# A change to a kernel

A Trainium2 kernel in raw Bass. Each change is traced through the code before it is run; then its result is given, and at the end why.

## The inputs

From the reference program:

~~~python
kernel_name = 'mk_gnn_preln_d4_gnn_r32_34ef06'
~~~

The reference program's inputs, by name, type and shape:

~~~text
x: float32 [3125, 256]
src: int32 [53125]
dst: int32 [53125]
edge_attr_4: float32 [53125, 4]
edge_attr_64: float32 [53125, 64]
L0_gnn_gamma: float32 [256]
L0_gnn_beta: float32 [256]
L0_gnn_W1: float32 [256, 256]
L0_gnn_a_src1: float32 [4, 64]
L0_gnn_a_dst1: float32 [4, 64]
L0_gnn_b1: float32 [256]
L0_gnn_W2: float32 [256, 256]
L0_gnn_a_src2: float32 [8, 32]
L0_gnn_a_dst2: float32 [8, 32]
L0_gnn_b2: float32 [256]
L0_gnn_Wu: float32 [512, 256]
L0_gnn_bu: float32 [256]
L1_gnn_mlp_w: float32 [5, 512, 256]
L1_gnn_mlp_b: float32 [5, 256]
L1_gnn_ew1: float32 [5, 1, 128]
L1_gnn_ew2: float32 [5, 3, 128]
L1_gnn_bn_g: float32 [5, 256]
L1_gnn_bn_b: float32 [5, 256]
L2_gnn_W: float32 [256, 256]
L2_gnn_b: float32 [256]
L3_gnn_W1: float32 [256, 576]
L3_gnn_b1: float32 [256]
L3_gnn_W2: float32 [256, 256]
L3_gnn_b2: float32 [256]
L3_gnn_W_ih: float32 [768, 256]
L3_gnn_b_ih: float32 [768]
L3_gnn_W_hh: float32 [768, 256]
L3_gnn_b_hh: float32 [768]
~~~

## The kernel

This version passes the check below. Parts that the changes do not touch are left out, as marked.

~~~python
from contextlib import ExitStack
import numpy as np
import concourse.bass as bass
from concourse import mybir
F32 = mybir.dt.float32
F16 = mybir.dt.float16
BF16 = mybir.dt.bfloat16
I32 = mybir.dt.int32
U32 = mybir.dt.uint32
ALU = mybir.AluOpType
ACT = mybir.ActivationFunctionType
AX = mybir.AxisListType
ET = mybir.EngineType
P = 128
# ... lines 15 to 21 left out
U = 4
GR = 128
NB = 4
S = GR * NB
GROUPS = S // U
CHX = CH + U
SL = 440
assert SL >= CH + NT - 1 and S >= CH + NT - 1 + NT * (U - 1) - (U - 1) and GROUPS % 4 == 0
# ... lines 30 to 33 left out
WD = 10
WC = WD * NT
CS = 6
CT = GROUPS * CS
# ... lines 38 to 43 stand in the diff
assert KP * KB == CH and WC <= AT and WIDE + WD <= AT and CT % 2 == 0 and CT // 2 <= 512
assert CT >= CH + -(-NP // WD) and (CT - CH + 1) * WD <= PITCH and 4096 * TENTH < 2 ** 24
HJ = 425
HP = E // HJ
HB = 17
HW = 16
HD = 512
# ... lines 51 to 59 left out
RJ = 13
# ... lines 61 to 66 left out
NC = NP // W
# ... lines 68 to 81 left out
    def did(self, instruction):
        instruction.then_inc(self.semaphore, 1)
        self.n += 1
        return self.n
    def need(self, n):
        self.engine.wait_ge(self.semaphore, self.base + n)
    def link(self, instruction):
        self.need(self.did(instruction))
# ... lines 90 to 104 left out
def column(ap, k):
    return ap[:, bass.ds(k, 1)]
def read_registers(nc, table, at, count, engine, top):
    _, values = nc.values_load_multi_w_load_instructions(
        table[0:1, bass.ds(at, count)], engines=[engine], min_val=0, max_val=top,
        skip_runtime_bounds_check_because="the table is clamped to this range when it is made")
    return values
def program(nc, a, out):
    top = ExitStack()
    with top:
        def sb(name, shape, dt, ctx=top):
            return ctx.enter_context(nc.sbuf_tensor(name, shape, dt))
        def ps(name, shape, dt, ctx):
            return ctx.enter_context(nc.psum_tensor(name, shape, dt))
# ... lines 119 to 126 left out
        def is_first(j):
            return isinstance(j, int) and j == 0
# ... lines 129 to 136 left out
        ident16 = sb("ident16", [P, P], F16)
# ... lines 138 to 142 left out
        group_table = sb("group_table", [1, GROUPS], I32)
        by_src_table = sb("by_src_table", [1, SL], I32)
        by_src_first = sb("by_src_first", [P, SL], F32)
        edge_place = sb("edge_place", [P, EJ], I32)
        src_step = sb("src_step", [P, S], I32)
# ... lines 148 to 157 left out
        early = top.enter_context(ExitStack())
        waits_passed = sem("waits_passed", True)
        blank = sb("blank", [P, BLANK, REC], I32, early)
        blank_ready = sem("blank_ready", True)
        blank_out = sem("blank_out", True)
        src_raw = sb("src_raw", [KP, KB, P], I32, early)
        dst_raw = sb("dst_raw", [KP, KB, P], I32, early)
        next_raw = sb("next_raw", [KP, KB], I32, early)
        key_step = sb("key_step", [P, CT], F32, early)
# ... lines 167 to 173 stand in the diff
        own_tile = sb("own_tile", [P, EJ], F32, early)
        run_place = sb("run_place", [P, EJ], F32, early)
        place_sum = sb("place_sum", [P, EJ], F32, early)
        offset = sb("offset", [P, GROUPS // 4], F32, early)
        src_all = sb("src_all", [P, EJ], I32, early)
# ... lines 179 to 181 left out
        last_step = sb("last_step", [P, S], F32, early)
        attr4_step = sb("attr4_step", [P, S, 4], F32, early)
        step_dram = dram("step_dram", [S], I32)
# ... lines 185 to 187 left out
        rec_dram = dram("rec_dram", [(SL + U) * P, REC], I32)
# ... lines 189 to 195 left out
        with ExitStack() as ctx:
            iota_i = sb("iota_i", [P, P], I32, ctx)
            pidx_i = sb("pidx_i", [P, 1], I32, ctx)
            iota_made, iota_order = sem("iota_made"), sem("iota_order")
            with nc.Block() as block:
# ... lines 201 to 214 left out
                def _(dve):
# ... lines 216 to 222 left out
                    o.did(nc.vector.tensor_scalar(ident16[:], iota_row[:], pidx[:, 0:1], None, ALU.is_equal))
# ... lines 224 to 256 left out
        def norm_scales(name, source, load=None, clear=None):
            with nc.Block() as block:
                made = []
                if load is not None:
# ... lines 261 to 263 left out
                def _(dve):
                    made.extend(norm_vector(dve, name, source))
                @block.scalar
                def _(act):
                    norm_root(act, *made)
# ... lines 269 to 280 left out
        with ExitStack() as ctx:
            col = sb("col", [NT, 8], F32, ctx)
            col_i = sb("col_i", [NT, 4], I32, ctx)
# ... lines 284 to 289 left out
            step_i = sb("step_i", [GR, NB], I32, ctx)
# ... lines 291 to 295 left out
            chunk_i = sb("chunk_i", [GR, NB], I32, ctx)
            table_i = sb("table_i", [GR, NB], I32, ctx)
            srcrow = sb("srcrow", [GR, NB, P], I32, ctx)
            dstrow = sb("dstrow", [GR, NB, P], I32, ctx)
# ... lines 300 to 307 left out
            hi_row = sb("hi_row", [KP, KB, P], I32, ctx)
            step_no = flat_acc[0:KP, 22 * ROW:22 * ROW + CT]
            step_no_i = flat_acc[0:KP, 22 * ROW + CT:22 * ROW + 2 * CT].bitcast(I32)
            iota_key_i = sb("iota_key_i", [P, NT, WD], I32, ctx)
            chunk_no = sb("chunk_no", [KP, 3, KB], F32, ctx)
            from_i = sb("from_i", [KP, 2, KB], I32, ctx)
# ... lines 314 to 317 left out
            edge_i = sb("edge_i", [P, EJ], I32, ctx)
# ... lines 319 to 322 left out
            bound_i = sb("bound_i", [BOUNDS, 1], I32, ctx)
            bound_row = sb("bound_row", [BOUNDS, P], I32, ctx)
# ... lines 325 to 331 left out
            node_i = sb("node_i", [P, NT], I32, ctx)
            node_rows = acc[:, 8:8 + NT // 4 + 1, 0:4 * P].bitcast(I32)
# ... lines 334 to 340 left out
            tile_i = sb("tile_i", [NT, 1], I32, ctx)
            steps_bc = sb("steps_bc", [NT, P], F32, ctx)
            iota_s = sb("iota_s", [NT, SL], I32, ctx)
            passed = sb("passed", [NT, SL], F32, ctx)
            sums = ps("c_sums", [P, 512], F32, ctx)
            first_all = ps("c_first_all", [P, 512], F32, ctx)
# ... lines 347 to 349 left out
            few = ps("few", [P, 512], F32, ctx)
            turned = [ps(f"turned{i}", [P, 512], F32, ctx) for i in range(4)]
# ... lines 352 to 363 left out
            with nc.Block() as block:
                @block.gpsimd
                def _(pool):
# ... lines 367 to 370 left out
                    nc.gpsimd.iota(iota_key_i[:], pattern=[[1, NT], [NT, WD]], base=0, channel_multiplier=0).then_inc(iotas_made, 1)
# ... lines 372 to 376 left out
                    for b in range(NB):
                        for rows, name in ((srcrow[:, b, :], "src"), (dstrow[:, b, :], "dst"),
                                           (attrrow[:, b].rearrange("p e c -> p (e c)"), "attr4")):
                            table = a[name].rearrange("(c e) -> c e", c=CHX) if name != "attr4" else \
                                a[name].rearrange("(c e) f -> c (e f)", c=CHX)
                            nc.gpsimd.indirect_dma_start(
                                rows, None, table, bass.IndirectOffsetOnAxis(ap=chunk_i[:, b:b + 1].bitcast(U32), axis=0)
# ... lines 384 to 390 left out
                def _(pe):
# ... lines 392 to 405 left out
                    for rows, step_scale in ((key_row, minus), (lo_row, None), (None, ones)):
                        for v in range(2):
                            if n >= 4:
                                pe.wait_ge(key_taken, n - 3)
                            parts = range(1) if rows is None else range(P)
                            target = turned[n % 4][0:len(parts), 0:half]
                            for b in range(KB):
                                t = nc.tensor.matmul(target, chunk_no[:, 2, b:b + 1] if rows is None else rows[:, b, :],
                                                     chunk_sel[:, b, v * half:(v + 1) * half], start=(b == 0),
                                                     stop=(b == KB - 1 and step_scale is None))
                            if step_scale is not None:
# ... lines 417 to 466 left out
                def _(dve):
# ... lines 468 to 474 left out
                    o.did(TS(bound[:, 0:1], pidx[0:BOUNDS], float(P), None, ALU.mult))
                    o.did(TS(node_f[:], iota_row[:, 0:NT], float(P), pidx[:, 0:1], ALU.mult, ALU.add))
# ... lines 477 to 489 left out
                    o.did(TS(last_one[:], iota_row[0:1, :], float(P - 1), None, ALU.is_equal))
                    o.did(nc.vector.memset(node_start[:, NT:], float(E)))
# ... lines 492 to 494 left out
                    o.link(nc.vector.scalar_tensor_tensor(bound[:, 2:3], bound[:, 2:3], float(P), bound[:, 3:4], ALU.mult, ALU.add))
# ... lines 496 to 509 left out
                    o.link(TS(col[:, CHUNKS:CHUNKS + 1], col[:, CHUNKS:CHUNKS + 1], float(U - 1), None, ALU.add))
# ... lines 511 to 513 left out
                    o.link(TS(chunks_bc[:], ones[0:NT, :], col[:, CHUNKS:CHUNKS + 1], float(U), ALU.mult, ALU.mult))
# ... lines 515 to 528 left out
                    o.link(TS(chunk_f[:], chunk_f[:], float(CHX - 1), None, ALU.min))
                    o.did(TS(tile_c[:], tile_f[:], float(NT - 1), None, ALU.min))
                    o.did(TS(tile_off[:], tile_f[:], float(P), None, ALU.mult))
# ... lines 532 to 550 left out
                    s.link(TS(own_tile[:], edge_f[:], float(E), float(P), ALU.is_ge, ALU.mult))
                    s.link(TT(src_tile[:], src_tile[:], own_tile[:], ALU.add))
                    s.did(TS(place_sum[:], edge_f[:], float(SL * P - E + 1), None, ALU.add))
                    s.link(TS(own_tile[:], edge_f[:], float(E), None, ALU.is_ge))
# ... lines 555 to 569 left out
                    k.did(TS(number, iota_row[0:KP, 0:KB], float(KP), pidx[0:KP, 0:1], ALU.mult, ALU.add))
                    k.did(TS(from_i[:, 0, :], dst_raw[:, :, 0], float(TENTH), None, ALU.mult))
                    k.link(TS(from_i[:, 1, :], next_raw[:], float(TENTH), None, ALU.mult))
                    k.did(nc.vector.scalar_tensor_tensor(key_row, dst_raw[:], float(NT), hi_row[:], ALU.mult, ALU.add))
                    k.did(nc.vector.scalar_tensor_tensor(lo_row, hi_row[:], -float(P), src_raw[:], ALU.mult, ALU.add))
                    k.did(TS(number_wc, number, float(WC), None, ALU.mult))
# ... lines 576 to 581 left out
                    k.did(nc.vector.memset(minus[:], -float(WC)))
# ... lines 583 to 593 left out
                    s.link(TS(tile_n[:, 0:1], sums[0:NT, 32:33], float(P - 1), None, ALU.add))
# ... lines 595 to 607 left out
                    s.link(nc.vector.scalar_tensor_tensor(node_start[:, 0:NT], node_n[:, 1, :], float(P), node_n[:, 2, :], ALU.mult, ALU.add))
# ... lines 609 to 612 left out
                    s.did(nc.vector.scalar_tensor_tensor(offset[:, 0:NT], sums[:, 64:64 + NT], float(P), offset[:, 0:NT], ALU.mult, ALU.add))
# ... lines 614 to 636 left out
                    TS(by_src_first[:], first_all[:, 0:SL], float(P), None, ALU.mult)
                    TS(by_src_table[:], first_all[0:1, 0:SL], float(NT - 1), None, ALU.min)
                @block.scalar
                def _(act):
# ... lines 641 to 651 left out
                    for n in range(6):
                        at = slice(n % 2 * (CT // 2), (n % 2 + 1) * (CT // 2))
                        act.wait_ge(turned_ready, n + 1)
                        nc.scalar.copy((key_step, lo_step, window)[n // 2][:, at], turned[n % 4][0:(P, P, 1)[n // 2], 0:CT // 2]).then_inc(key_taken, 1)
                    norm_root(act, *norms[1])
        with ExitStack() as ctx:
# ... lines 658 to 661 left out
            bias_rep = sem("bias_rep")
            zs = sb("zs", [P, 2, D], F32, ctx)
            zT = sb("zT", [P, 2, 2, P], F32, ctx)
            dsmall = sb("dsmall", [P, 2, NT], F32, ctx)
# ... lines 666 to 671 stand in the diff
            p_zT = [ps(f"p_zT{i}", [P, 2, P], F32, ctx) for i in range(2)]
            p_h = [ps(f"p_h{i}", [P, HD], F32, ctx) for i in range(2)]
            p_s = [ps(f"p_s{i}", [P, 2 * HW], F32, ctx) for i in range(2)]
            p_b = ps("p_b", [1, 1024], F32, ctx)
            w_order, w_ready, bias_mm, bias_sb = sem("w_order"), sem("w_ready"), sem("bias_mm"), sem("bias_sb")
            dvar, droot = sem("dvar"), sem("droot")
            with nc.Block() as block:
                @block.vector
                def _(dve):
                    o = Order(dve, w_order)
                    dve.wait_ge(w_in, 160)
                    for k in range(2):
                        for n in range(2):
# ... lines 685 to 687 left out
                            at = HD + n * HW
                            o.did(nc.vector.tensor_copy(wall[:, k, at:at + 8].rearrange("p (h o) -> p h o", o=2),
                                                        score_w[:, k, n, 0:4].unsqueeze(2).broadcast_to([P, 4, 2])))
                            o.link(nc.vector.tensor_copy(wall[:, k, at + 8:at + 16], score_w[:, k, n, 4:12]))
# ... lines 692 to 710 left out
                def _(pool):
                    o = Order(pool, table_order)
                    TT, TS, STT = nc.gpsimd.tensor_tensor, nc.gpsimd.tensor_scalar, nc.gpsimd.scalar_tensor_tensor
                    by_step = window[:].rearrange("o (b i) -> o b i", i=CS)
# ... lines 715 to 727 stand in the diff
                    o.link(TT(place_f[:], place_f[:], side_f[:], ALU.add))
                    o.did(nc.gpsimd.tensor_copy(take_table[:], place_f[:]))
# ... lines 730 to 736 stand in the diff
                def _(act):
                    act.wait_ge(dvar, 1)
                    nc.scalar.activation(dinv[:], dsmall[:, 1, :], ACT.Sqrt).then_inc(droot, 1)
# ... lines 740 to 809 left out
        def rounds(engine, work):
            for k in range(4):
                work(k, k, 0)
            with engine.Fori(1, GROUPS // 4 - 1) as i:
                for k in range(4):
                    work(i * 4 + k, k, i)
            for k in range(4):
                work(GROUPS - 4 + k, k, GROUPS // 4 - 1)
        def within(j, ahead):
            return not isinstance(j, int) or j + ahead < GROUPS
        with ExitStack() as ctx:
# ... lines 821 to 823 left out
            with ExitStack() as inner:
                idx = [sb(f"idx{r}", [P, U], I32, inner) for r in range(4)]
# ... lines 826 to 835 left out
                lo_hot = [sb(f"lo_hot{q}", [P, CS, P], BF16, inner) for q in range(2)]
                key_hot = [sb(f"key_hot{q}", [P, CS, WC], BF16, inner) for q in range(2)]
                nothing = sb("nothing", [P, HALVES], F16, inner)
# ... lines 839 to 841 left out
                found = sb("found", [P, U, HW], F32, inner)
                best = sb("best", [P, HW], F32, inner)
                fall = [sb(f"fall{q}", [P, HW], F32, inner) for q in range(2)]
# ... lines 845 to 850 stand in the diff
                p_node = ps("p_node", [P, 512], F32, inner)
                p_top = p_node[:, 0:U * (HW + 1)].rearrange("p (u h) -> p u h", u=U)
                p_tab = p_node[:, P:P + 2 * U * HW].rearrange("p (u h) -> p u h", u=U)
                rows_in = [sem(f"a_rows_in{r}") for r in range(4)]
                rep_in = [sem(f"a_rep_in{q}") for q in range(2)]
                (idx_ready, scores_ready, turned_in, run_ready, run_turned, rhs_ready, hot_ready, away_ready, tops, fall_ready, hi_ready,
                 scale_ready, hotT_ready, tab_ready, arg_ready, weight_ready, msg_ready, sums_ready, added,
                 hots_ready, counted, evacuated, empty_ready, x_out, stored, apart_ready, g_order) = (sem("a_" + x) for x in (
                     "idx_ready", "scores_ready", "turned_in", "run_ready", "run_turned", "rhs_ready", "hot_ready", "away_ready", "tops",
                     "fall_ready", "hi_ready", "scale_ready", "hotT_ready", "tab_ready", "arg_ready", "weight_ready", "msg_ready",
                     "sums_ready", "added", "hots_ready", "counted", "evacuated", "empty_ready", "x_out", "stored", "apart_ready", "order"))
# ... lines 862 to 865 left out
                with nc.Block() as block:
                    @block.sync
                    def _(sp):
                        def work(g, k, i):
                            q = k % 2
                            if not (isinstance(g, int) and g < 2):
# ... lines 872 to 878 left out
                            if isinstance(g, int) and g == 1:
                                sp.dma_start(x_dram, x_sb[:]).then_inc(x_out, 16)
                            if k == 3 and not is_first(i):
                                store(i - 1, i)
                        def store(r, i):
# ... lines 884 to 887 left out
                            table = store_table[:].rearrange("o r v -> o (r v)")
                            (to,) = read_registers(nc, table, r * 2, 1, ET.SP, PITCH - WIDE)
                            (side,) = read_registers(nc, table, r * 2 + 1, 1, ET.SP, AT)
                            sp.dma_start(count_dram.rearrange("(k p) n -> p k n", p=P)[:, :, bass.ds(to, WIDE)],
                                         taken[:, :, bass.ds(side, WIDE)]).then_inc(stored, 16)
# ... lines 893 to 901 left out
                    def _(act):
                        def indices(g, r):
                            nc.scalar.copy(idx[r][:], src_step[:, bass.ds(g * U, U)]).then_inc(idx_ready, 1)
                        def take_scores(g, r, i):
                            act.wait_ge(rows_in[r], i * 64 + 64)
                            if not (isinstance(g, int) and g == 0):
                                act.wait_ge(turned_in, g)
                            nc.scalar.copy(scores[:].rearrange("p (u h) -> p u h", u=U), slots(r)).then_inc(scores_ready, 1)
                        def edge_hot(g, r):
                            if not (isinstance(g, int) and g < 4):
                                act.wait_ge(sums_ready, g - 3)
                            if not (isinstance(g, int) and g == 0):
                                act.wait_ge(hot_ready, g)
                            for u in range(U):
                                m = nc.scalar.activation(away[:, u, :], iota_row[:], ACT.Abs, bias=column(dl_step, g * U + u), scale=-1.0)
# ... lines 917 to 919 left out
                        def node_hot(g, q, n):
                            act.wait_ge(rep_in[q], n * 80 + 80)
                            if not is_first(g):
# ... lines 923 to 931 left out
                        def evacuate(b, n, r):
                            act.wait_ge(counted, n)
                            if is_first(b):
                                act.wait_ge(empty_ready, 2)
                            if r is not None and not is_first(r):
                                act.wait_ge(stored, r * 16)
                            (at,) = read_registers(nc, take_table[:].rearrange("o r k -> o (r k)"), b, 1, ET.Activation, HALVES - CS * WD)
                            nc.scalar.copy(taken[:, :, bass.ds(at, CS * WD)].rearrange("p k (v d) -> p v k d", v=CS),
                                           counts[:].rearrange("p (v c) -> p v c", v=CS)[:, :, 0:WC].rearrange("p v (k d) -> p v k d", d=WD)
                                           ).then_inc(evacuated, 1)
# ... lines 942 to 949 stand in the diff
                                r, n = after(k, i, 1)
                                node_hot(j + 1, r % 2, n * 2 + r // 2)
                            if within(j, 2):
                                edge_hot(j + 2, (k + 2) % 4)
                            if within(j, 4):
# ... lines 955 to 960 stand in the diff
                                              blank[:].rearrange("p r c -> p (r c)").unsqueeze(1).broadcast_to([P, SL // BLANK, BLANK * REC])
                                              ).then_inc(blank_out, 16)
                        for g in range(4):
                            indices(g, g)
                        edge_hot(0, 0)
                        edge_hot(1, 1)
                        node_hot(0, 0, 0)
                        take_scores(0, 0, 0)
# ... lines 969 to 975 stand in the diff
                            nc.gpsimd.indirect_dma_start(
                                rows[r][:, u, :], None, att_dram,
                                bass.IndirectOffsetOnAxis(ap=idx[r][:, u:u + 1].bitcast(U32), axis=0)).then_inc(rows_in[r], 16)
                        def work(j, k, i):
                            if within(j, 3):
                                pool.wait_ge(idx_ready, j + 4)
                                if not is_first(j):
                                    pool.wait_ge(sums_ready, j)
# ... lines 984 to 986 left out
                        nc.gpsimd.memset(nothing[:], 0.0).then_inc(empty_ready, 1)
# ... lines 988 to 992 left out
                        nc.gpsimd.memset(x_sb[:], 0.0).then_inc(empty_ready, 1)
# ... lines 994 to 996 left out
                    def _(pe):
                        def turn(g):
                            pe.wait_ge(scores_ready, g + 1)
                            if not is_first(g):
# ... lines 1001 to 1003 left out
                        def turn_back(g):
                            pe.wait_ge(run_ready, g + 1)
                            if not is_first(g):
# ... lines 1007 to 1009 left out
                        def node_tops(g, r):
                            pe.wait_ge(rhs_ready, g + 1)
                            pe.wait_ge(hot_ready, g + 1)
                            if not is_first(g):
                                pe.wait_ge(arg_ready, g)
                            for u in range(U):
                                m = nc.tensor.matmul(p_top[:, u, :], hot[r][:, u, :], rhs[:, u, :], start=True, stop=True)
                            m.then_inc(tops, 1)
                        def look_up(g, tile):
                            pe.wait_ge(hotT_ready, g + 1)
                            pe.wait_ge(hi_ready, g + 1)
                            if not is_first(g):
# ... lines 1022 to 1026 left out
                        def add_up(j, k, u):
                            pe.wait_ge(msg_ready, j * U + u + 1)
                            if u == 0 and not is_first(j):
                                pe.wait_ge(added, j)
                            for side in range(2):
                                m = nc.tensor.matmul(p_out[:, side, 0:HALF], hot[k][:, u, :], rows[k][:, u, side * HALF:(side + 1) * HALF],
                                                     start=(u == 0), stop=(u == U - 1))
# ... lines 1034 to 1040 stand in the diff
                                nc.tensor.matmul(counts[:, v * HALVES:(v + 1) * HALVES], ident16[:], nothing[:], start=True, stop=False,
                                                 skip_group_check=True)
                        def carry(at):
                            nc.tensor.matmul(counts[:, 0:WC].rearrange("p (k d) -> p k d", d=WD), ident16[:], taken[:, :, bass.ds(at, WD)],
                                             start=False, stop=False, skip_group_check=True)
                        def count(q, v, at):
                            return nc.tensor.matmul(counts[:, bass.ds(at, WC)] if v else counts[:, 0:WC], lo_hot[q][:, v, :], key_hot[q][:, v, :],
# ... lines 1048 to 1076 stand in the diff
                                work(i * 4 + k, k, tiles)
                        turn(0)
                        turn_back(0)
                        node_tops(0, 0)
                        look_up(0, read_registers(nc, group_table, 0, 1, ET.PE, NT - 1)[0])
                        turn(1)
                        body(0, False)
                        with pe.Fori(1, GROUPS // 4 - 1) as i:
                            body(i, False)
                        body(GROUPS // 4 - 1, True)
                    @block.vector
                    def _(dve):
# ... lines 1089 to 1127 left out
                        def count_hots(g, q, first, last):
                            for v in range(first, last):
                                TS(lo_hot[q][:, v, :], iota_bf[:], column(lo_step, g * CS + v), None, ALU.is_equal)
                                one = TS(key_hot[q][:, v, :], iota_key[:], column(key_step, g * CS + v), None, ALU.is_equal)
                            if last == CS:
                                one.then_inc(hots_ready, 1)
                        def edge_places(k, i):
                            if k == 0:
                                return TS(own_tile[:], src_tile[:], column(iota_row, i), None, ALU.is_equal)
                            if k == 1:
                                return nc.vector.tensor_tensor_scan(run_place[:], own_tile[:], own_tile[:], column(offset, i), ALU.add, ALU.max)
                            if k == 2:
                                return TT(run_place[:], run_place[:], own_tile[:], ALU.mult)
                            return TT(place_sum[:], place_sum[:], run_place[:], ALU.add)
                        def weigh(j, k, u):
                            row = heads(rows[k][:, u, 0:SUMS])
# ... lines 1144 to 1156 stand in the diff
                            o.enter(j)
                            q = k % 2
                            before, ahead = not is_first(j), within(j, 1)
                            dve.wait_ge(rows_in[k], i * 64 + 64)
# ... lines 1161 to 1167 left out
                            o.need(n)
                            TS(zz[:], zz[:], 0.0, None, ALU.min).then_inc(arg_ready, 1)
                            n = scale_sums(j - 1, 1 - q, tile_before) if before else o.skip(1)
                            if ahead:
# ... lines 1172 to 1178 stand in the diff
                                for u in range(1, U):
                                    weigh(j, k, u)
                                return
                            n = o.did(no_edge(j + 1))
# ... lines 1183 to 1205 left out
                            count_hots(j + 1, 1 - q, 4, CS)
                            if within(j, 2):
                                run_up(j + 2, q, (i + (k + 2) // 4) * 2 + (k + 2) % 4 // 2)
                            assert o.n == PER
                        tile = read_registers(nc, group_table, 0, 1, ET.DVE, NT - 1)[0]
# ... lines 1211 to 1220 left out
                        count_hots(0, 0, 0, CS)
                        run_up(1, 1, 0)
                        o.begin(PER)
                        tiles = (None, *read_registers(nc, group_table, 0, 5, ET.DVE, NT - 1))
                        for k in range(4):
                            work(k, k, 0, tiles[k], tiles[k + 2])
                        with dve.Fori(1, GROUPS // 4 - 1) as i:
                            tiles = read_registers(nc, group_table, i * 4 - 1, 6, ET.DVE, NT - 1)
                            for k in range(4):
                                work(i * 4 + k, k, i, tiles[k], tiles[k + 2])
                        tiles = (*read_registers(nc, group_table, GROUPS - 5, 5, ET.DVE, NT - 1), None)
                        for k in range(4):
                            work(GROUPS - 4 + k, k, GROUPS // 4 - 1, tiles[k], tiles[k + 2])
                        o.need(o.n)
# ... lines 1235 to 1241 stand in the diff
                den = sb("den", [P, NT, HW], F32, inner)
                val = sb("val", [P, 5, HD], F32, inner)
                neg = sb("neg", [P, 5, HD], F32, inner)
                valT = sb("valT", [P, 5, 4, P], F32, inner)
                p_val = [ps(f"p_val{v}", [P, 4, P], F32, inner) for v in range(2)]
                p_uni = [ps(f"p_uni{v}", [P, D], F32, inner) for v in range(2)]
# ... lines 1248 to 1252 left out
                p_fold = [ps(f"p_fold{v}", [P, 2 * D], F32, inner) for v in range(3)]
# ... lines 1254 to 1256 left out
                p_feat = ps("p_feat", [4 * NT, P], F32, inner)
                feat_turned, feat_high, feat_low, feat_ready = (sem("c_feat_" + x) for x in ("turned", "high", "low", "ready"))
# ... lines 1259 to 1373 left out
        early.close()
        end_stage()
        with ExitStack() as ctx:
# ... lines 1377 to 1383 left out
            p_hi = [ps(f"p_hi{m}", [P, W], F32, ctx) for m in range(2)]
            p_lo = [ps(f"p_lo{m}", [P, W], F32, ctx) for m in range(2)]
            p_new = [ps(f"p_new{m}", [P, W], F32, ctx) for m in range(2)]
            p_turn = [ps(f"l_p_turn{v}", [P, 2, P], F32, ctx) for v in range(2)]
# ... lines 1388 to 1433 left out
            records = [sb(f"records{q}", [P, RJ, REC], I32, ctx) for q in range(3)]
            in_chunk = sb("in_chunk", [P, EJ], I32, ctx)
            in_group = sb("in_group", [P, EJ], I32, ctx)
# ... lines 1437 to 1476 left out
            def sum_up(dve, l, c):
                for m in range(2):
                    at = l * (2 * NC) + c * 2 + m
                    dve.wait_ge(low_out, at + 1)
                    dve.wait_ge(new_ready, at + 1)
                    nc.vector.tensor_tensor(node_sum[m][:], p_hi[m][:], low_sb[m][:], ALU.add).then_inc(agg_ready, 1)
                    dve.wait_ge(agg_ready, at + 3)
                    nc.vector.tensor_tensor(node_sum[m][:], node_sum[m][:], dinv_rep[:, bass.ds(c * W, W)], ALU.mult).then_inc(halfway, 1)
                    dve.wait_ge(halfway, at + 1)
                    dve.wait_ge(news, at + 1)
                    nc.vector.tensor_tensor(node_sum[m][:], node_sum[m][:], p_new[m][:], ALU.add).then_inc(new_taken, 1)
            with nc.Block() as block:
# ... lines 1489 to 1503 left out
                def _(pool):
# ... lines 1505 to 1509 left out
                    for b in range(EJ // RJ):
# ... lines 1511 to 1515 left out
                        for j in range(RJ):
                            at = b * RJ + j
                            if at >= PACE and at % PACE == 0:
                                pool.wait_ge(sums, at // PACE)
                            nc.gpsimd.indirect_dma_start(
                                rec_dram, bass.IndirectOffsetOnAxis(ap=edge_place[:, at:at + 1].bitcast(U32), axis=0),
# ... lines 1522 to 1659 left out
        with ExitStack() as ctx:
# ... lines 1661 to 1673 left out
            p_turn = [ps(f"g_p_turn{v}", [P, 2, P], F32, ctx) for v in range(2)]
            p_prod = [ps(f"g_p_prod{v}", [P, D], F32, ctx) for v in range(2)]
            p_conv = [ps(f"g_p_conv{v}", [P, 2, D], F32, ctx) for v in range(2)]
# ... lines 1677 to 1747 left out
            with nc.Block() as block:
# ... lines 1749 to 1780 left out
                def _(act):
                    act.nop().then_inc(counted, 2)
                    def count_row(t, q, n):
                        act.wait_ge(rows_in[q], n * 16 + 16)
                        act.wait_ge(counted, t + 2)
                        nc.scalar.activation(row_copy[:], rows[q][:], ACT.Copy, accum_out=column(degsrc, t)).then_inc(counted, 1)
# ... lines 1787 to 1797 left out
                def _(dve):
                    dve.nop().then_inc(x_added, 2)
                    o = Order(dve, g_order)
                    def finish(t, q):
                        dve.wait_ge(counted, t + 3)
                        o.did(nc.vector.tensor_scalar(has_deg[q][:], column(degsrc, t), 0.5, None, ALU.is_ge))
                        o.link(nc.vector.tensor_scalar(inv_deg[q][:], column(degsrc, t), 1.0, None, ALU.max))
# ... lines 1805 to 1818 left out
        with ExitStack() as ctx:
# ... lines 1820 to 1826 left out
            with ExitStack() as inner:
                row_parts = sb("row_parts", [P, NT, 3, D], BF16, inner)
                attr_w = sb("attr_w", [P, D], F32, inner)
                with ExitStack() as inmost:
# ... lines 1831 to 1834 left out
                    p_turn = [ps(f"m_p_turn{v}", [P, 2, P], F32, inmost) for v in range(2)]
                    p_parts = [[ps(f"m_p_parts{v}{n}", [P, D], F32, inmost) for n in range(2)] for v in range(2)]
# ... lines 1837 to 1910 left out
                group_rows = [sb(f"m_group_rows{q}", [P, U, REC], I32, inner) for q in range(4)]
                attrs = [sb(f"m_attrs{q}", [P, U, ED], F32, inner) for q in range(2)]
                ends = [rows[:, :, ED:ED + ENDS] for rows in group_rows]
                idx = [sb(f"m_idx{q}", [P, 4], I32, inner) for q in range(2)]
# ... lines 1915 to 1921 left out
                p_hotT = ps("p_hotT", [P, 4, P], BF16, inner)
                p_attrT = ps("p_attrT", [P, 2, P], F32, inner)
                p_pre = [ps(f"p_pre{q}", [P, 2, 2, D], F32, inner) for q in range(2)]
                p_sum = [ps(f"p_sum{v}", [P, 2, D], F32, inner) for v in range(2)]
                (idx_ready, turn_hot_ready, sum_hot_ready, hotT_ps, attrT_ps, turned_sb, pre_done, pre_added, msg_ready, sums_ready,
                 added, local_ready) = (sem("e_" + x) for x in (
                     "idx_ready", "turn_hot_ready", "sum_hot_ready", "hotT_ps", "attrT_ps", "turned_sb", "pre_done", "pre_added", "msg_ready",
                     "sums_ready", "added", "local_ready"))
# ... lines 1930 to 1937 left out
                with nc.Block() as block:
# ... lines 1939 to 1971 left out
                    def _(pe):
# ... lines 1973 to 1983 left out
                        def products(g, q, i, tiles):
                            pe.wait_ge(turned_sb, g + 1)
                            pe.wait_ge(pre_added, g + 1)
                            for v in range(2):
                                for half in range(2):
                                    own = slice(half * ED, (half + 1) * ED)
                                    nc.tensor.matmul(p_pre[q][:, half, v, :], attrT[q][own, v, :], attr_w[own, :],
                                                     start=(v == 0), stop=False, skip_group_check=True)
                            for u in range(4):
                                for n in range(3):
                                    r = nc.tensor.matmul(p_pre[q][:, u % 2, u // 2, :], hotT[q][:, u, :],
                                                         row_parts[:, bass.ds(tiles[u], 1), n, :].rearrange("p o d -> p (o d)"),
                                                         start=False, stop=(u >= 2 and n == 2), skip_group_check=True)
                            r.then_inc(pre_done, 1)
                        def add_up(g, q):
                            pe.wait_ge(msg_ready, g + 1)
                            pe.wait_ge(sum_hot_ready, g + 1)
                            for v in range(2):
                                pe.wait_ge(added, g * 4 + 2 * v + 2)
                                for u in range(2):
                                    r = nc.tensor.matmul(p_sum[v][:, u, :], sum_hot[q][:, 2 * v + u, :], msg[q][:, 2 * v + u, :], start=True, stop=True)
                                r.then_inc(sums_ready, 1)
                        def pair_of(i, slot, n):
                            tiles = read_registers(nc, by_src_table, i * 8 + 4, 8, ET.PE, NT - 1)
                            products(i * 2 + 1, 1, i, tiles[0:4])
                            turn(i * 2 + 2, 0, slot, n)
                            add_up(i * 2, 0)
                            products(i * 2 + 2, 0, i + 1, tiles[4:8])
                            turn(i * 2 + 3, 1, slot + 1, n)
                            add_up(i * 2 + 1, 1)
                        turn(0, 0, 0, 0)
                        products(0, 0, 0, read_registers(nc, by_src_table, 0, 4, ET.PE, NT - 1))
                        turn(1, 1, 1, 0)
                        two_pairs(pe, pair_of)
                        products(GL - 1, 1, GL // 2 - 1, read_registers(nc, by_src_table, SL - 4, 4, ET.PE, NT - 1))
                        add_up(GL - 2, 0)
                        add_up(GL - 1, 1)
                    @block.scalar
                    def _(act):
                        act.nop().then_inc(idx_ready, 2)
                        act.nop().then_inc(attrs_ready, 2)
                        def pack(g, q, slot, n):
                            act.wait_ge(group_in[slot], n * 16 + 16)
                            if not (isinstance(g, int) and g < 2):
                                act.wait_ge(attrT_ps, g + 1)
                            nc.scalar.copy(attrs[q][:], group_rows[slot][:, :, 0:ED].bitcast(F32)).then_inc(attrs_ready, 1)
                        def prepare(g, q, i, slot, n):
                            act.wait_ge(group_in[slot], n * 16 + 16)
                            if i is not None:
# ... lines 2033 to 2035 left out
                            if i is not None:
# ... lines 2037 to 2043 left out
                        def widen_hot(g, q):
                            act.wait_ge(turn_hot_ready, g + 1)
                            if not (isinstance(g, int) and g < 2):
                                act.wait_ge(sums_ready, g * 2 - 2)
# ... lines 2048 to 2067 left out
                    def _(dve):
# ... lines 2069 to 2072 left out
                        def choose(g, q, i, slot, n):
                            dve.wait_ge(group_in[slot], n * 16 + 16)
                            if i is not None:
# ... lines 2076 to 2078 left out
                            if i is not None:
# ... lines 2080 to 2085 left out
                        def sum_parts(g, q, i):
                            dve.wait_ge(rows_in[q], i * 64 + 64)
                            dve.wait_ge(pre_done, g + 1)
                            if not is_first(g):
                                dve.wait_ge(sums_ready, g * 2 - 2)
# ... lines 2091 to 2093 left out
                        def add_sums(g, q, tiles):
                            for u in range(4):
                                if u % 2 == 0:
                                    dve.wait_ge(sums_ready, g * 2 + u // 2 + 1)
                                dve.wait_ge(added, g * 4 + u + 4)
                                own = agg_sum[:, bass.ds(tiles[u], 1), :].rearrange("p o d -> p (o d)")
                                TT(own, own, p_sum[u // 2][:, u % 2, :], ALU.add).then_inc(added, 1)
                        def work(g, q, i, tiles, slot, n):
                            choose(g + 2, q, i + 1, slot, n)
                            sum_parts(g + 1, 1 - q, i + q)
                            add_sums(g, q, tiles)
                        def pair_of(i, slot, n):
                            tiles = read_registers(nc, by_src_table, i * 8, 8, ET.DVE, NT - 1)
# ... lines 2107 to 2112 left out
                        tiles = read_registers(nc, by_src_table, SL - 8, 8, ET.DVE, NT - 1)
                        sum_parts(GL - 1, 1, GL // 2 - 1)
                        add_sums(GL - 2, 0, tiles[0:4])
                        add_sums(GL - 1, 1, tiles[4:8])
# ... lines 2117 to 2127 left out
            p_t = [ps(f"u_p_t{q}", [P, 2, P], F32, ctx) for q in range(2)]
            p_rz = [ps(f"u_p_rz{q}", [P, 2 * D], F32, ctx) for q in range(2)]
            p_n = [ps(f"u_p_n{q}", [P, 2 * D], F32, ctx) for q in range(2)]
# ... lines 2131 to 2142 left out
            with nc.Block() as block:
# ... lines 2144 to 2163 left out
                def _(pe):
# ... lines 2165 to 2171 left out
                    def work(t, q, i):
                        if not (isinstance(t, int) and t == NT - 1):
# ... lines 2174 to 2190 left out
                def _(act):
# ... lines 2192 to 2198 left out
                    def work(t, q, i):
                        left = NT - t if isinstance(t, int) else NT
# ... lines 2201 to 2213 left out
                def _(dve):
# ... lines 2215 to 2220 left out
                    def work(t, q, i):
                        o.enter(t)
                        left = NT - t if isinstance(t, int) else NT
# ... lines 2224 to 2226 left out
                        o.did(STT(gates[q][:], b2[:, 0:2 * D], column(degsrc, t), bh[:, 0:2 * D], ALU.mult, ALU.add))
                        o.did(STT(cand[q][:, 0:D], b2[:, 2 * D:], column(degsrc, t), bi[:, 2 * D:], ALU.mult, ALU.add))
# ... lines 2229 to 2283 left out
~~~

## The check

Each version is built for the chip and then run in the instruction-level simulator with its race detector on. The run must end, and the outputs must be finite and agree with the reference within bounds. A version can fail by a data race, a semaphore race, a deadlock, NaN or inf, wrong values, a read of memory that it has not written, or a refusal by the build. The simulator fills memory that was never written with NaN and refuses most reads of bytes that still belong to an earlier tile.

## Change 1, to the kernel above

~~~diff
--- before.py
+++ after.py
@@ -38,6 +38,7 @@
 ROUNDS = GROUPS // 4
 AT = 256
 HALVES = 512
+CARRY, AT_BITS = 512, 3
 WIDE = 4 * CS * WD
 PITCH = 3584
 TENTH, TENTH_BITS = 3277, 15
@@ -167,7 +168,7 @@
         lo_step = sb("lo_step", [P, CT], F32, early)
         iota_key = sb("iota_key", [P, WC], BF16, early)
         window = sb("window", [1, CT], F32, early)
-        step_table = sb("step_table", [1, GROUPS, CS], I32, early)
+        step_word = sb("step_word", [1, GROUPS], I32, early)
         take_table = sb("take_table", [1, ROUNDS, 4], I32, early)
         store_table = sb("store_table", [1, ROUNDS, 2], I32, early)
         src_tile = sb("src_tile", [P, EJ], F32, early)
@@ -666,6 +667,8 @@
             side_f = sb("side_f", [1, ROUNDS, 4], F32, ctx)
             place_f = sb("place_f", [1, ROUNDS, 4], F32, ctx)
             at_f = sb("at_f", [1, GROUPS, CS - 1], F32, ctx)
+            shift_f = sb("shift_f", [1, GROUPS, CS - 1], F32, ctx)
+            word_f = sb("word_f", [1, 2, GROUPS], F32, ctx)
             ahead_f = sb("ahead_f", [1, GROUPS - 1], F32, ctx)
             same_f = sb("same_f", [1, GROUPS - 1], F32, ctx)
             table_order = sem("table_order")
@@ -715,13 +718,15 @@
                     firsts = by_step[:, :, 0].rearrange("o (r k) -> o r k", k=4)
                     flat_f = place_f[:].rearrange("o r k -> o (r k)")
                     o.did(nc.gpsimd.memset(side_f[:], 0.0))
-                    o.did(nc.gpsimd.memset(step_table[:, 0:1, 0:1], WIDE))
+                    o.did(nc.gpsimd.memset(word_f[:, 0, 0:1], WIDE))
+                    for v in range(CS - 1):
+                        o.did(nc.gpsimd.memset(shift_f[:, :, v:v + 1], float(CARRY << v * AT_BITS)))
                     o.did(TT(at_f[:], by_step[:, :, 1:], by_step[:, :, 0:1].broadcast_to([1, GROUPS, CS - 1]), ALU.subtract))
                     o.did(TT(place_f[:], firsts, firsts[:, :, 0:1].broadcast_to([1, ROUNDS, 4]), ALU.subtract))
                     o.did(TT(ahead_f[:], by_step[:, 1:, 0], by_step[:, 0:GROUPS - 1, 0], ALU.subtract))
                     o.link(TT(same_f[:], by_step[:, 1:, 0], by_step[:, 0:GROUPS - 1, CS - 1], ALU.subtract))
                     o.did(TS(same_f[:], same_f[:], -1.0, 1.0, ALU.mult, ALU.add))
-                    o.did(TS(step_table[:, :, 1:], at_f[:], float(AT), None, ALU.mult))
+                    o.did(TT(at_f[:], at_f[:], shift_f[:], ALU.mult))
                     o.link(nc.gpsimd.memset(side_f[:].rearrange("o (r v) k -> o r v k", v=2)[:, :, 1, :], float(AT)))
                     o.did(TS(place_f[:], place_f[:], float(WD), None, ALU.mult))
                     o.link(TS(ahead_f[:], ahead_f[:], float(WD), None, ALU.mult))
@@ -730,7 +735,12 @@
                     o.link(TT(ahead_f[:], ahead_f[:], flat_f[:, 0:GROUPS - 1], ALU.add))
                     o.link(TS(ahead_f[:], ahead_f[:], -float(WIDE), None, ALU.add))
                     o.link(TT(ahead_f[:], ahead_f[:], same_f[:], ALU.mult))
-                    o.did(TS(step_table[:, 1:, 0], ahead_f[:], float(WIDE), None, ALU.add))
+                    o.did(TS(word_f[:, 0, 1:], ahead_f[:], float(WIDE), None, ALU.add))
+                    o.link(TT(word_f[:, 1, :], at_f[:, :, 0], at_f[:, :, 1], ALU.add))
+                    for v in range(2, CS - 1):
+                        o.link(TT(word_f[:, 1, :], word_f[:, 1, :], at_f[:, :, v], ALU.add))
+                    o.link(TT(word_f[:, 1, :], word_f[:, 1, :], word_f[:, 0, :], ALU.add))
+                    o.did(nc.gpsimd.tensor_copy(step_word[:], word_f[:, 1, :]))
                     o.did(TS(store_table[:, :, 0], firsts[:, :, 0], float(WD), None, ALU.mult))
                     o.link(nc.gpsimd.tensor_copy(store_table[:, :, 1], side_f[:, :, 0]))
                 @block.scalar
@@ -845,6 +855,7 @@
                 scale = [sb(f"scale{q}", [P, HW], F32, inner) for q in range(2)]
                 p_out = ps("p_out", [P, 2, 512], F32, inner)
                 counts = ps("counts", [P, CS * AT], F32, inner)
+                idle = ps("idle", [P, 240], F32, inner)
                 p_step = ps("p_step", [P, 512], F32, inner)
                 p_in = p_step[0:U * HW, 0:P]
                 p_run = p_step[:, P:P + U * HW].rearrange("p (u h) -> p u h", u=U)
@@ -942,8 +953,6 @@
                         def work(j, k, i):
                             act.wait_ge(arg_ready, j + 1)
                             nc.scalar.activation(slots(k), zz[:], ACT.Exp).then_inc(weight_ready, 1)
-                            if not is_first(j):
-                                evacuate(j - 1, j, i if k == 1 else None)
                             if within(j, 2):
                                 take_scores(j + 2, *after(k, i, 2))
                             if within(j, 1):
@@ -955,6 +964,7 @@
                                 indices(j + 4, k)
                             if within(j, 1):
                                 rescale(j + 1, (k + 1) % 2)
+                            evacuate(j, j + 1, i if k == 0 else None)
                             if isinstance(j, int) and j == 3:
                                 act.wait_ge(blank_ready, 2)
                                 act.dma_start(rec_dram[0:SL * P, :].rearrange("(p n r) c -> p n (r c)", p=P, r=BLANK),
@@ -969,7 +979,6 @@
                         take_scores(1, 1, 0)
                         rescale(0, 0)
                         rounds(act, work)
-                        evacuate(GROUPS - 1, GROUPS, None)
                     @block.gpsimd
                     def _(pool):
                         def gather(r, u):
@@ -1034,7 +1043,8 @@
                             if u == U - 1:
                                 m.then_inc(sums_ready, 1)
                         def clear(j):
-                            pe.wait_ge(empty_ready, 1 if is_first(j) else 2)
+                            if isinstance(j, int) and j < 2:
+                                pe.wait_ge(empty_ready, j + 1)
                             if not is_first(j):
                                 pe.wait_ge(evacuated, j)
                             for v in range(CS * AT // HALVES):
@@ -1048,29 +1058,39 @@
                                                     start=False, stop=True, skip_group_check=True)
                         def work(j, k, tiles):
                             q = k % 2
+                            keep_clock(2)
                             if within(j, 1):
                                 turn_back(j + 1)
-                                node_tops(j + 1, (k + 1) % 4)
-                            table = step_table[:].rearrange("o b i -> o (b i)")
-                            at = (*read_registers(nc, table, j * CS, 1, ET.PE, HALVES - WD),
-                                  *read_registers(nc, table, j * CS + 1, CS - 1, ET.PE, (CS - 1) * AT))
-                            add_up(j, k, 0)
-                            add_up(j, k, 1)
+                            (word,) = read_registers(nc, step_word, j, 1, ET.PE, 2 ** 24 - 1)
                             clear(j)
                             if not is_first(j):
-                                carry(at[0])
+                                carry(nc.s_assert_within(word & (CARRY - 1), 0, HALVES - WD,
+                                                         skip_runtime_bounds_check_because="the word's low bits are such a column when it is made"))
+                            if within(j, 1):
+                                node_tops(j + 1, (k + 1) % 4)
                             pe.wait_ge(hots_ready, j + 1)
-                            for v in range(CS // 2):
-                                count(q, v, at[v])
-                            add_up(j, k, 2)
-                            for v in range(CS // 2, CS):
-                                m = count(q, v, at[v])
+                            for v in range(CS):
+                                m = count(q, v, at_word(word, v))
                             m.then_inc(counted, 1)
+                            keep_clock(2)
+                            add_up(j, k, 0)
                             if within(j, 2):
                                 turn(j + 2)
+                            keep_clock(2)
+                            add_up(j, k, 1)
+                            keep_clock(2)
+                            add_up(j, k, 2)
                             if within(j, 1):
                                 look_up(j + 1, tiles[k])
                             add_up(j, k, U - 1)
+                        def at_word(word, v):
+                            if v == 0:
+                                return 0
+                            return nc.s_assert_within((word >> (1 + AT_BITS * (v - 1))) & (7 * AT), 0, v * AT,
+                                                      skip_runtime_bounds_check_because="the word holds at most v places at step v when it is made")
+                        def keep_clock(n):
+                            for i in range(n):
+                                nc.tensor.matmul(idle[:], ident16[:], nothing[:, 0:240], start=True, stop=True, skip_group_check=True)
                         def body(i, last):
                             tiles = read_registers(nc, group_table, i * 4 + 1, 3 if last else 4, ET.PE, NT - 1)
                             for k in range(4):
@@ -1144,13 +1164,13 @@
                             TT(row[:, :, 0:HEAD - 1], row[:, :, 0:HEAD - 1], row[:, :, HEAD - 1:].broadcast_to([P, HW, HEAD - 1]),
                                ALU.mult).then_inc(msg_ready, 1)
                         def scale_sums(j, q, tile):
-                            dve.wait_ge(sums_ready, j + 1)
                             dve.wait_ge(scale_ready, j + 1)
                             if not is_first(j):
                                 dve.wait_ge(added, j)
                             own = heads(flat(acc[:, bass.ds(tile, 1), 0:SUMS]))
                             return o.did(TT(own, own, over(scale[q][:], HEAD), ALU.mult))
-                        def add_sums(tile):
+                        def add_sums(j, tile):
+                            dve.wait_ge(sums_ready, j + 1)
                             own = flat(acc[:, bass.ds(tile, 1), :]).rearrange("p (s n) -> p s n", s=2)
                             TT(own, own, p_out[:, :, 0:HALF], ALU.add).then_inc(added, 1)
                         def work(j, k, i, tile_before, tile_after):
@@ -1172,7 +1192,7 @@
                                 run_ends(j + 1)
                             o.need(n)
                             if before:
-                                add_sums(tile_before)
+                                add_sums(j - 1, tile_before)
                             dve.wait_ge(weight_ready, j + 1)
                             weigh(j, k, 0)
                             if not ahead:
@@ -1235,7 +1255,7 @@
                         tile = tiles[4]
                         n = scale_sums(GROUPS - 1, 1, tile)
                         o.need(n)
-                        add_sums(tile)
+                        add_sums(GROUPS - 1, tile)
                         dve.wait_ge(added, GROUPS)
                         nc.vector.tensor_copy(F_sb[:], acc[:, :, SUMS:].rearrange("p t c -> p c t"))
             with ExitStack() as inner:
~~~

### Trace

1. Hunks in order.
- Constants: adds `CARRY, AT_BITS = 512, 3`.
- Stage tables: `step_table` [1,GROUPS,CS] becomes `step_word` [1,GROUPS].
- Scratch: adds `shift_f` and `word_f`.
- Pool table code, two hunks: fields are scaled, summed and copied into `step_word`.
- PSUM: adds `idle` [P,240] F32.
- ScalarE: `evacuate` moves from group j+1 to the end of group j, and its tail call goes.
- PE `clear`: waits on `empty_ready` only for j < 2.
- PE `work`: reordered, reads one word per group, and gains `keep_clock`, which reads `ident16` and `nothing` and writes `idle`.
- VectorE: the `sums_ready` wait moves from `scale_sums` to `add_sums`, with matching call sites.

2. Does the packed word hold every field exactly? `CARRY << v * AT_BITS` gives 512, 4096, 32768, 2^18 and 2^21 for steps 1 to 5. The carry column is at most 512 - 10 = 502, below 512. Step v holds at most v, so step 5 adds at most 5·2^21 and every partial sum is below 2^24, exact in fp32. For v=1, `word >> 1` moves bit 9 to bit 8; for v=5, `word >> 13` moves bit 21 to bit 8. The mask `7 * AT` then yields place·256. The arithmetic closes.

3. Are the Pool dependences linked? The `shift_f` memsets and the `at_f` subtraction are counted by `did`, and the later `o.link(TT(same_f...))` waits for the whole count before `at_f` is multiplied. That product is followed by links before `word_f[:, 1, :]` is formed. `word_f[:, 0, 1:]` is `did`, then the next `link` covers it. The copy to `step_word` follows a linked sum, and its readers sit in a later block. Both `word_f` rows are fully written: element 0 of row 0 by the memset, the rest by the TS. Closed.

4. Space. `step_table` at GROUPS=128 took 3072 B per partition and `step_word` takes 512 B; the scratch adds 2560 + 1024 B in one stage. That growth is small. PSUM: `p_out` 4 KiB, `counts` 6 KiB, `idle` 960 B, `p_step` 2 KiB, `p_node` 2 KiB. Rounded to banks that is 2+3+1+1+1 = 8, an exact fit. Would `idle` share a bank with `p_step`? The earlier stage places two 128-byte `p_s` tensors before the 4 KiB `p_b`, making 2+2+2+2 banks, which is consistent with bank rounding. The allocator's own line is not printed; no collision is established here.

5. Evacuation. `evacuate(j, j + 1, ...)` waits `counted` j+1. PE counts of j need `hots_ready` j+1, made by `count_hots(j, ...)` in VectorE's group j-1. They also follow `clear(j)`, which needs `evacuated` j from ScalarE's group j-1. For j=0, nothing is needed; for j=5, `evacuated` 5 comes from groups 0 to 4; for j=127, `evacuate` sits inside `work`, so the removed tail call is replaced. The round argument changes from k==1 with j-1 to k==0 with j: both name group 4i. Closed for order on `counts` and `taken`.

6. Can the moves deadlock? PE group j now runs `node_tops(j + 1)` before the counts and `add_up(j,k,0)` after them. `node_tops` needs `rhs_ready` j+2 and `arg_ready` j+1; the printed VectorE order makes neither wait on `counted` j+1. `turn(j + 2)` needs `scores_ready` j+3, and ScalarE's `take_scores(j + 2, ...)` precedes its `evacuate(j)`. `add_up(j,k,0)` needs `added` j, given by `add_sums(j - 1, ...)` before `weigh(j, k, 0)`. The printed lines show no cycle; the bodies of `run_up` and `rescale` are left out.

7. Moved `sums_ready` wait. `scale_sums` reads and writes only `acc` and `scale`, ordered by `scale_ready` and `added`. The read of `p_out` in `add_sums` is directly preceded by `dve.wait_ge(sums_ready, j + 1)`. The last group calls `add_sums(GROUPS - 1, tile)`, waiting 128. Closed.

8. `clear`. Group 0 waits `empty_ready` 1, group 1 waits 2. Group 2 onward needs no wait, since the engine has passed 2 already. The `taken` read in `carry` follows `evacuated`. Closed for `clear` itself.

9. `keep_clock`. Legality: fp16 operands of [128,128] and [128,240] give 240 fp32 columns, under one bank. `ident16` is made in an earlier block. No reader uses `idle`, and its writers are all on PE. The remaining operand is `nothing`, written in this block by `nc.gpsimd.memset(nothing[:], 0.0).then_inc(empty_ready, 1)`.

10. Is the first read of `nothing` ordered behind that memset? In the passing version the first reader is `clear(0)`, after `pe.wait_ge(empty_ready, 1 ...)`. Now `work(0, 0, ...)` begins with `keep_clock(2)`, and `clear(0)` with its wait comes two statements later. PE's earlier calls are `turn(0)`, `turn_back(0)`, `node_tops(0, 0)`, `look_up(0, ...)` and `turn(1)`. Their printed waits are on `scores_ready`, `run_ready`, `rhs_ready`, `hot_ready`, `hotT_ready` and `hi_ready`; none is `empty_ready`.

11. Does an indirect path order it? `scores_ready` 1 needs `rows_in[0]` 64, from gathers issued by Pool. Even if the memset stands before the gathers in Pool's program (the lines between are left out), issue is not completion. The Trainium skill's GPSIMD page says that a Pool instruction's completion gates only what waits on its semaphore and does not hold back the next Pool instruction; each core moves on when its own share is done. A gather's DMA semaphore therefore says that its data landed, not that the memset's write landed on all 128 partitions. The printed waiter on the memset's completion, `evacuate` with `empty_ready` 2, is on ScalarE after PE's group 0 counts. A wait in the omitted Pool or sync lines could alone close this; none is printed.

12. Value effect: in time the memset has very likely finished, and `idle` is never read, so NaN or wrong results would not appear from it. The fault is the missing order between a Pool write and a PE read of the same SBUF bytes, which a race detector reports regardless of value.

13. Weighing: packing, evacuation, the moved wait and the visible wait graph hold. The first `keep_clock(2)` of group 0 reads `nothing` ahead of the first PE wait that covers its memset. The residual doubt is an unseen wait, or credit for Pool order through the gathers. The forecast is a data race on `nothing`.

Verdict before the run: it fails with a data race (chance of passing: 40 in 100).

### Result

The version failed with a data race.

~~~text
RaceCondition: Single-core race (core 0)
READ(nothing) without proper synchronization with prior op WRITE(nothing) which is Pool instruction #84, but this READ is only synchronized with Pool instructions through #83.
Prior Instruction I-2454 :  PL Memset out=[dt.float16@nothing_set:[[512, 128], [1, 512]]] mode=Const constant=0  update:S[a_empty_ready]++1
Current Instruction I-2695 :  PE Matmult out=[dt.float32@idle_set:[[240, 128], [1, 240]]] in=[dt.float16@nothing_set:[[512, 128], [1, 240]], dt.float16@ident16_set:[[128, 128], [1, 128]]] start_tensor_calc=True stop_tensor_calc=True tile_size=(128, 128) tile_position=(0, 0) 
~~~

## Trying a fix

Step 10 found this fault: I-2695 is a `keep_clock` matmul into `idle`, and I-2454, Pool instruction #84, is the memset of `nothing` that it reads; PE is ordered only through #83. PE must wait for `empty_ready` 1 before the first `keep_clock(2)`.

~~~diff
--- before.py
+++ after.py
@@ -1059,4 +1059,6 @@
                         def work(j, k, tiles):
                             q = k % 2
+                            if is_first(j):
+                                pe.wait_ge(empty_ready, 1)
                             keep_clock(2)
                             if within(j, 1):
~~~

Group 0 now waits for the memset's own completion before any read of `nothing`, and later PE reads follow that wait. The count 1 is the one `clear(0)` already uses, so no new semaphore value or memory is needed, and the memset does not visibly depend on PE's group 0. The remaining risk is a second fault hidden behind this early stop, in the moved `evacuate` or `sums_ready` wait, where some bodies are left out. Chance of passing: 75 in 100.

The patched version passed the check.

The pass confirms that the added wait closes the race, and no hidden second fault appeared; the patched version was not run on a chip. The patch cures the fault and keeps the fillers: PE's first read of `nothing` now follows the memset's completion. In group 0 the wait also holds `turn_back(1)`, which stands between the first `keep_clock(2)` and `clear(0)`, until the memset has completed. `clear(0)`'s own wait for 1 is now redundant.

## Why change 1 failed

The rule, from the message, is that a read must be synchronized with the writing instruction itself, not merely its predecessor on Pool. In the original kernel the first printed read of `nothing` stood in `clear`, behind its own wait.

On a chip, an early read could put arbitrary values into `idle`, but the change adds no reader of `idle`, so by the code only the checker objects (not run on a chip). Real accumulation in `counts` still starts after `clear(0)`'s wait.

The trace in hindsight. The forecast before the first run was right, and step 10 decided it. Two small slips: step 10 says `clear(0)` comes "two statements later", but the `if`, the word read and then `clear(j)` make it the third; step 11's "The printed waiter on the memset's completion" omits PE's own `clear(0)` and `clear(1)`, which also come too late. Step 11 left open an unseen wait, and step 13 also credit through the gathers; the message's "only synchronized with Pool instructions through #83" settles both. Step 12's "very likely finished" is a timing guess. Step 4's bank packing rested on an unprinted allocator; the patched version's pass settles that the build and check accept it.

To carry over. When added filler matmuls reuse a constant tile, find the first trip's read of that tile and check that it is ordered after the completion of the tile's own write, even if the filler's result is never read.
